# Result write-back ring of the expert phase widened from two slots to four, its Pool/ScalarE handshake reworked, and the routing placement step moved within the first FFN pass on VectorE

A Trainium2 kernel in raw Bass, reviewed for correctness before it was run.

## The reference

~~~python
import numpy as np
import jax
import jax.numpy as jnp
def _softmax(x, axis=-1):
    return jax.nn.softmax(x, axis=axis)
def _gelu(x):
    return jax.nn.gelu(x, approximate=True)
def _silu(x):
    return jax.nn.silu(x)
def _sigmoid(x):
    return jax.nn.sigmoid(x)
def _layernorm(x, axis=-1, eps=1e-05):
    m = jnp.mean(x, axis=axis, keepdims=True)
    v = jnp.var(x, axis=axis, keepdims=True)
    return (x - m) / jnp.sqrt(v + eps)
def _scatter_add(tgt, idx, src, axis=0):
    return tgt.at[idx].add(src)
def _segment_sum(src, seg, n):
    return jax.ops.segment_sum(src, seg, n)
kernel_name = 'mk_macaron_d1_jaxref_r8_043eac'
def setup_inputs(seed: int=0):
    np.random.seed(seed)
    _w = jnp.asarray
    def _L0_attn_setup():
        import jax, jax.numpy as jnp
        import numpy as np
        from jax import lax
        N_EMBD = 128
        N_HEAD = 16
        HEAD_DIM = N_EMBD // N_HEAD
        EPS = 1e-06
        B, T = (4, 256)
        def _feature_map(x):
            return jax.nn.elu(x) + 1.0
        key = jax.random.key(seed)
        ks = jax.random.split(key, 5)
        scale = 1.0 / np.sqrt(N_EMBD)
        return {'x': jax.random.normal(ks[0], (B, T, N_EMBD), jnp.float32), 'W_attn': jax.random.normal(ks[1], (N_EMBD, 3 * N_EMBD), jnp.float32) * scale, 'b_attn': jax.random.normal(ks[2], (3 * N_EMBD,), jnp.float32) * 0.01, 'W_proj': jax.random.normal(ks[3], (N_EMBD, N_EMBD), jnp.float32) * scale, 'b_proj': jax.random.normal(ks[4], (N_EMBD,), jnp.float32) * 0.01}
    _L0_attn_in = _L0_attn_setup()
    def _L0_ffn_setup():
        import jax, jax.numpy as jnp
        import numpy as np
        B, S = (4, 64)
        H = 128
        I = 352
        E = 8
        K = 2
        IS = 176
        key = jax.random.key(seed)
        ks = jax.random.split(key, 8)
        def init(k, shape, fan_in):
            return (jax.random.normal(k, shape, jnp.float32) / np.sqrt(fan_in)).astype(jnp.float32)
        return {'hidden_states': jax.random.normal(ks[0], (B, S, H), jnp.float32), 'gate_w': init(ks[1], (H, E), H), 'Wg': init(ks[2], (E, H, I), H), 'Wu': init(ks[3], (E, H, I), H), 'Wd': init(ks[4], (E, I, H), I), 'Sg': init(ks[5], (H, IS), H), 'Su': init(ks[6], (H, IS), H), 'Sd': init(ks[7], (IS, H), IS)}
    _L0_ffn_in = _L0_ffn_setup()
    _d = {'L0_attn_x': _L0_attn_in['x'], 'L0_attn_W_attn': _L0_attn_in['W_attn'], 'L0_attn_b_attn': _L0_attn_in['b_attn'], 'L0_attn_W_proj': _L0_attn_in['W_proj'], 'L0_attn_b_proj': _L0_attn_in['b_proj'], 'L0_ffn_gate_w': _L0_ffn_in['gate_w'], 'L0_ffn_Wg': _L0_ffn_in['Wg'], 'L0_ffn_Wu': _L0_ffn_in['Wu'], 'L0_ffn_Wd': _L0_ffn_in['Wd'], 'L0_ffn_Sg': _L0_ffn_in['Sg'], 'L0_ffn_Su': _L0_ffn_in['Su'], 'L0_ffn_Sd': _L0_ffn_in['Sd']}
    _x0 = _d['L0_attn_x']
    _d['L0_attn_x'] = jax.random.normal(jax.random.fold_in(jax.random.key(seed), 1), (32, 256, 128), dtype=_x0.dtype)
    del _x0
    return _d
def reference(L0_attn_x, L0_attn_W_attn, L0_attn_b_attn, L0_attn_W_proj, L0_attn_b_proj, L0_ffn_gate_w, L0_ffn_Wg, L0_ffn_Wu, L0_ffn_Wd, L0_ffn_Sg, L0_ffn_Su, L0_ffn_Sd):
    def _L0_attn_ref(x, W_attn, b_attn, W_proj, b_proj):
        import jax, jax.numpy as jnp
        import numpy as np
        from jax import lax
        N_EMBD = 128
        N_HEAD = 16
        HEAD_DIM = N_EMBD // N_HEAD
        EPS = 1e-06
        B, T = (4, 256)
        def _feature_map(x):
            return jax.nn.elu(x) + 1.0
        Bb, Tt, C = x.shape
        qkv = x @ W_attn + b_attn
        q, k, v = jnp.split(qkv, 3, axis=-1)
        def to_heads(t):
            return t.reshape(Bb, Tt, N_HEAD, HEAD_DIM).transpose(1, 0, 2, 3)
        q = _feature_map(to_heads(q))
        k = _feature_map(to_heads(k))
        v = to_heads(v)
        def step(carry, inp):
            kv, ksum = carry
            qt, kt, vt = inp
            kv = kv + kt[..., :, None] * vt[..., None, :]
            ksum = ksum + kt
            num = jnp.einsum('bhi,bhij->bhj', qt, kv)
            den = jnp.einsum('bhi,bhi->bh', qt, ksum)[..., None] + EPS
            return ((kv, ksum), num / den)
        init = (jnp.zeros((Bb, N_HEAD, HEAD_DIM, HEAD_DIM), x.dtype), jnp.zeros((Bb, N_HEAD, HEAD_DIM), x.dtype))
        _, y = lax.scan(step, init, (q, k, v))
        y = y.transpose(1, 0, 2, 3).reshape(Bb, Tt, C)
        return y @ W_proj + b_proj
    def _L0_ffn_ref(hidden_states, gate_w, Wg, Wu, Wd, Sg, Su, Sd):
        import jax, jax.numpy as jnp
        import numpy as np
        B, S = (4, 64)
        H = 128
        I = 352
        E = 8
        K = 2
        IS = 176
        b, s, h = hidden_states.shape
        x = hidden_states.reshape(-1, h)
        T = x.shape[0]
        logits = x @ gate_w
        top_v, top_i = jax.lax.top_k(logits, K)
        top_p = jax.nn.softmax(top_v, axis=-1)
        combine = jnp.zeros((T, E), x.dtype).at[jnp.arange(T)[:, None], top_i].add(top_p)
        g = jnp.einsum('th,ehi->tei', x, Wg)
        u = jnp.einsum('th,ehi->tei', x, Wu)
        d = jnp.einsum('tei,eih->teh', jax.nn.silu(g) * u, Wd)
        expert_out = jnp.einsum('te,teh->th', combine, d)
        shared = jax.nn.silu(x @ Sg) * (x @ Su) @ Sd
        return (expert_out + shared).reshape(b, s, h)
    x = L0_attn_x
    x = x + 0.5 * _L0_ffn_ref(_layernorm(x, axis=-1), L0_ffn_gate_w, L0_ffn_Wg, L0_ffn_Wu, L0_ffn_Wd, L0_ffn_Sg, L0_ffn_Su, L0_ffn_Sd)
    x = x + _L0_attn_ref(_layernorm(x, axis=-1), L0_attn_W_attn, L0_attn_b_attn, L0_attn_W_proj, L0_attn_b_proj)
    x = x + 0.5 * _L0_ffn_ref(_layernorm(x, axis=-1), L0_ffn_gate_w, L0_ffn_Wg, L0_ffn_Wu, L0_ffn_Wd, L0_ffn_Sg, L0_ffn_Su, L0_ffn_Sd)
    return x
_drawn_inputs = setup_inputs
def setup_inputs(seed=0):
    import zlib
    import numpy as np
    out = dict(_drawn_inputs(seed))
    spreads = {}
    factors = {'L0_attn_b_attn': 3.526, 'L0_attn_b_proj': 3.795}
    for name, (base, spread) in spreads.items():
        noise = np.random.default_rng([zlib.crc32(name.encode()), seed]).standard_normal(out[name].shape)
        drawn = base * np.exp(spread * noise) if base else spread * noise
        out[name] = jnp.asarray(drawn.astype(out[name].dtype))
    for name, factor in factors.items():
        out[name] = (out[name] * factor).astype(out[name].dtype)
    return out
~~~

## The kernel before

This version passed the check below.

Parts that the change does not touch are left out, as marked.

~~~python
import math
from contextlib import ExitStack
import concourse.bass as bass
from concourse import mybir
F32, F16, I32, U32 = mybir.dt.float32, mybir.dt.float16, mybir.dt.int32, mybir.dt.uint32
ALU = mybir.AluOpType
ACT = mybir.ActivationFunctionType
AX = mybir.AxisListType
P = 128
D = 128
E = 8
K = 2
FI = 352
FS = 176
B, S = 32, 256
T = B * S
TILE = P
NJ = 4
GT = NJ * TILE
NG = T // GT
HEADS, HD = 16, 8
BLK = 256
HALVES = BLK // P
NBLK = T * K // BLK + E
NC = 3
FP = NC * P
SC = 2
UNITS = SC
SW = FS // SC
REGION = T + BLK
ROWS = E * REGION + E * BLK
WORDS = 130
NOTOK = float(1 << 20)
SX, SWT, SH, SY, SBIAS = 10, 8, 2, 4, 10
SF = SX + SWT
ONE_ROW = 32
KAPPA = 1.0 / 0.3755206739412637 ** 2
R1, R2 = -3.3344031124410334, 4.997372853377801
EPS_LN, EPS_DEN = 1e-5, 1e-6
VD = HD + 1
KVW = HEADS * HD * VD
PHASES = 5
LAST = 4
XE = 4
PASS = 2 * XE
ROWS_AHEAD = 4
def macaron(nc, x, w_attn, b_attn, w_proj, b_proj, gate_w, wg, wu, wd, sg, su, sd, out):
    ctx = ExitStack()
    with ctx:
        def sb(name, shape, dt=F32):
            return ctx.enter_context(nc.sbuf_tensor(name, shape, dt))
        def ps(name, shape, dt=F32):
            return ctx.enter_context(nc.psum_tensor(name, shape, dt))
        def sem(name):
            return ctx.enter_context(nc.semaphore(name))
        routed = nc.dram_tensor("routed_rows", (ROWS, WORDS), F32).ap()
        result = nc.dram_tensor("expert_results", (K * T, D), F32).ap()
        X = sb("X", [P, T // P * D])
        PR = sb("PR", [P, NG * NJ * K])
        WGU = sb("WGU", [P, 2, 2 * E * FP], F16)
        WG, WU = WGU[:, :, 0:E * FP], WGU[:, :, E * FP:2 * E * FP]
        WD = sb("WD", [P, 2, E * NC * D], F16)
        GW = sb("GW", [P, 2, E], F16)
        SGW = sb("SGW", [P, 2, FS], F16)
        SUW = sb("SUW", [P, 2, FS], F16)
        SDW = sb("SDW", [P, 2, SC * D], F16)
        AW = sb("AW", [P, 2, 3 * D], F16)
        PW = sb("PW", [P, 2, D], F16)
        WSIZE = E * NC * D
# ... lines 70 to 122 left out
        cum = sb("cum", [P, E])
        past = sb("past", [P, NBLK, E])
        eb = sb("eb", [P, NBLK])
        startb = sb("startb", [P, NBLK])
        rowf = sb("rowf", [P, NBLK])
        row_i = sb("row_i", [P, NBLK], I32)
        exp_i = sb("exp_i", [P, NBLK + 2], I32)
        xe = [sb(f"xe{v}", [P, HALVES, WORDS]) for v in range(XE)]
        eT = [sb(f"eT{u}", [P, 2, BLK], F16) for u in range(2)]
        esil = [sb(f"esil{u}", [P, NC * BLK]) for u in range(2)]
        eh32 = [sb(f"eh32{u}", [P, NC * BLK]) for u in range(2)]
        ehT = [sb(f"ehT{u}", [P, 2, NC, BLK], F16) for u in range(2)]
        ey = [sb(f"ey{u}", [P, HALVES, D]) for u in range(2)]
        places = sb("places", [P, NBLK * HALVES])
        eidx = [sb(f"eidx{u}", [P, HALVES], U32) for u in range(2)]
        carrier = sb("carrier", [P, 2])
        ticket = sb("ticket", [P, ROWS_AHEAD])
        Y = [reused("p (j k d) -> p j k d", j=NJ, k=K, d=D) for u in range(2)]
        YL = [space[:, u * K * GT:(u + 1) * K * GT].rearrange("p (j k d) -> p j k d", j=NJ, k=K) for u in range(LAST)]
        xa = sb("xa", [P, 2, NJ, D], F16)
        xaT = sb("xaT", [P, 2, GT], F16)
        expo = sb("expo", [P, 2, 2, 2 * D])
        qk = sb("qk", [P, 2, 2, 2 * D])
        val = sb("val", [P, 2, 2, HEADS, VD])
        kv = reused("p (q a w) -> p q a w", q=2, a=2, w=KVW)
        num = reused("p (j h v) -> p j h v", j=NJ, h=HEADS, v=VD)
        rden = sb("rden", [P, NJ, HEADS])
        y32 = reused("p (j d) -> p j d", j=NJ, d=D)
        yaT = sb("yaT", [P, 2, GT], F16)
        is_row = sb("is_row", [P, 2])
        ffn = [0]
        PSUM = ps("PSUM", [P, 8 * 512])
        def bank(n, m=1):
            return PSUM[:, 512 * n:512 * (n + m)]
        PT = bank(0).bitcast(F16)
        PL = [bank(1), bank(5)]
        PG = [bank(3), bank(4)]
        PS = [[(bank(2), bank(4)), (bank(3), bank(5))], [(bank(3), bank(4)), (bank(3), bank(4))]]
        HIDDEN = [bank(4, 2)[0:SW, :].rearrange("p (c t) -> p c t", c=SC),
                  bank(1, 2)[0:SW, :].rearrange("p (c t) -> p c t", c=SC)]
        PQKV = bank(3, 2).rearrange("p (a c) -> p a c", a=2)
        PT32 = bank(0)
        PXN = bank(7).rearrange("p (j d) -> p j d", j=NJ)
        POS = [bank(6), bank(2)]
        KV0 = (3 * 512 - KVW) // 2
        PKV = bank(5, 3)[:, KV0:KV0 + KVW]
        PE_T = bank(7).bitcast(F16)
        PE_Y = bank(6)
        s_small_weights, s_first_tokens, s_tokens = sem("s_small_weights"), sem("s_first_tokens"), sem("s_tokens")
        s_filled, s_constants, s_weights_low, s_weights_high = sem("s_filled"), sem("s_constants"), sem("s_weights_low"), sem("s_weights_high")
        s_expert_weights, s_bias_zeroed = [sem(f"s_expert_weights{w}") for w in range(3)], sem("s_bias_zeroed")
        s_phase = sem("s_phase")
        s_gates_high, s_gates_low = sem("s_gates_high"), sem("s_gates_low")
        s_norm_high, s_norm_low, s_norm_turned, s_xT = sem("s_norm_high"), sem("s_norm_low"), sem("s_norm_turned"), sem("s_xT")
        s_logits, s_chosen, s_positions, s_placed_rows = sem("s_logits"), sem("s_chosen"), sem("s_positions"), sem("s_placed_rows")
        s_margin, s_tanh = sem("s_margin"), sem("s_tanh")
        s_shared_gates, s_shared_ups, s_shared_silu, s_shared_hidden, s_shared_high, s_shared_low, s_shared_out, s_shared_added = (
            sem("s_shared_gates"), sem("s_shared_ups"), sem("s_shared_silu"), sem("s_shared_hidden"), sem("s_shared_high"), sem("s_shared_low"), sem("s_shared_out"), sem("s_shared_added"))
        s_scattered = [sem(f"s_scattered{v}") for v in range(ROWS_AHEAD)]
        s_row_words, s_second_tokens = sem("s_row_words"), sem("s_second_tokens")
        s_row_ends, s_padded, s_tables = sem("s_row_ends"), sem("s_padded"), sem("s_tables")
        s_block_rows = [sem(f"s_block_rows{v}") for v in range(XE)]
        s_block_turned, s_block_T, s_block_products, s_block_silu, s_block_hidden, s_block_high, s_block_low, s_block_out, s_block_results, s_block_places = (
            sem("s_block_turned"), sem("s_block_T"), sem("s_block_products"), sem("s_block_silu"), sem("s_block_hidden"), sem("s_block_high"), sem("s_block_low"),
            sem("s_block_out"), sem("s_block_results"), sem("s_block_places"))
        s_carrier = sem("s_carrier")
        s_ticket = sem("s_ticket")
        s_results = [sem("s_results0"), sem("s_results1")]
        s_Y = [sem("s_Y0"), sem("s_Y1")]
        s_YL = [sem(f"s_YL{u}") for u in range(LAST)]
        s_combined, s_weighed, s_deviations = sem("s_combined"), sem("s_weighed"), sem("s_deviations")
        s_attn_high, s_attn_low, s_attn_turned, s_xaT = sem("s_attn_high"), sem("s_attn_low"), sem("s_attn_turned"), sem("s_xaT")
        s_qkv_products, s_qkv_parts, s_features, s_outer, s_running_sums, s_sums_read = (
            sem("s_qkv_products"), sem("s_qkv_parts"), sem("s_features"), sem("s_outer"), sem("s_running_sums"), sem("s_sums_read"))
        s_y, s_y_high, s_y_turned, s_yaT, s_projected, s_attention_added = (
            sem("s_y"), sem("s_y_high"), sem("s_y_turned"), sem("s_yaT"), sem("s_projected"), sem("s_attention_added"))
        s_stored = sem("s_stored")
        def wait(eng, s, v):
            if not isinstance(v, int) or v > 0:
                eng.wait_ge(s, v)
        def phase_end(eng, n):
# ... lines 204 to 213 left out
        def fours(eng, first, last, step):
# ... lines 215 to 219 left out
            for n in range(last - XE, last):
                step(n, n % XE)
        def eights(eng, first, step, ring):
            for n in range(first, first + XE):
                step(n, (n - first) % ring)
# ... lines 225 to 238 left out
            step(-2, 0, False, False, True, False)
            step(-1, 1, False, True, True, False)
            step(0, 0, True, True, True, False)
            with eng.Fori(0, (NG - 4) // 2) as i:
                step(i * 2 + 1, 1, True, True, True, True)
                step(i * 2 + 2, 0, True, True, True, True)
            step(NG - 3, 1, True, True, True, True)
            step(NG - 2, 0, True, True, False, True)
            step(NG - 1, 1, True, False, False, True)
            step(NG, 0, False, False, False, True)
        def scattered(f, v):
            return 16 * K * NJ * (NG // ROWS_AHEAD + (NG // 2 if f and v < 2 else 0))
        def known(g):
            return 1 if g == 0 else 4 if g < 4 else 8 + (g - 4) // 4 * 4
        def weight_parts(w, b):
            if not isinstance(w, int) or w < 2:
                src = space[:, bass.ds(w * WSIZE + b * 2 * FI, 2 * FI)].rearrange("p (e i) -> p e i", e=2)
                return [([WGU[:, a, bass.ds(w * (E * FP) + b * 2 * FP, 2 * FP)].rearrange("p (e i) -> p e i", e=2)[:, :, 0:FI]
                          for a in range(2)], src)]
            v, e, q = expert_w[2].rearrange("p (e c h) -> p e c h", e=E, c=NC), slice(2 * b, 2 * b + 2), FI - 2 * P
            d = [WD[:, a, :].rearrange("p (e c h) -> p e c h", e=E, c=NC) for a in range(2)]
            return [([x[:, e, 0:NC - 1, :] for x in d], v[:, e, 0:NC - 1, :]), ([x[0:q, e, NC - 1, :] for x in d], v[0:q, e, NC - 1, :])]
        def cols(n, width, at=0, size=None):
            return bass.ds(n * width + at, width if size is None else size)
        def X3(n):
            return X[:, cols(n, GT)].rearrange("p (j d) -> p j d", j=NJ)
        block = ctx.enter_context(nc.Block())
        @block.sync
        def _(sp):
# ... lines 268 to 294 left out
            def pads(f):
                wait(sp, s_row_ends, f + 1)
                ends = nc.values_load_multi_w_load_instructions(base_i[0:1, :], engines=[sp.engine], min_val=0,
                                                                max_val=(E - 1) * REGION + T,
# ... lines 299 to 303 left out
            def load_block(f):
                def step(n, v):
# ... lines 306 to 309 left out
                    m = n - f * NBLK
                    wait(sp, s_block_T, n - (XE - 1))
                    wait(sp, s_block_places, n - (XE - 1))
                    if isinstance(m, int) and m < XE:
                        at = first_rows[m]
# ... lines 315 to 318 left out
                return step
            def results(g):
                return result[bass.ds(g * (GT * K), GT * K), :].rearrange("(p j k) d -> p j k d", p=P, k=K)
            def load_results(g, u):
                wait(sp, s_combined, g - 1)
                sp.dma_start(Y[u], results(g)).then_inc(s_Y[u], 16)
            def load_last(g, u):
                sp.dma_start(YL[u], results(g)).then_inc(s_YL[u], 16)
            sp.wait_ge(s_filled, 1)
            for e in range(E):
                sp.dma_start(routed[E * REGION + e * BLK:E * REGION + (e + 1) * BLK, :].rearrange("(p h) w -> p h w", p=P),
                             pad_rows[:, :, :]).then_inc(s_padded, 16)
            for f in range(2):
                pads(f)
                sp.wait_ge(s_tables, f + 1)
                first_rows = [sp.value_load(row_i[0:1, m:m + 1], min_val=0, max_val=ROWS - BLK) for m in range(XE)]
                sp.drain().then_inc(s_phase, 1)
                for v in range(ROWS_AHEAD):
                    sp.wait_ge(s_scattered[v], scattered(f, v))
                eights(sp, f * NBLK, load_block(f), XE)
                sp.drain().then_inc(s_phase, 1)
                for u in range(2):
                    sp.wait_ge(s_results[u], 16 * HALVES * (NBLK // 2 - u) * (f + 1))
                if f == 0:
                    pairs(sp, 0, NG, load_results)
            def store(g):
                sp.wait_ge(s_combined, g + (NG + 1))
                sp.dma_start(out[bass.ds(g * GT, GT), :].rearrange("(j p) d -> p j d", p=P), X3(g)).then_inc(s_stored, 16)
            for u in range(LAST):
                load_last(u, u)
            with sp.Fori(0, NG // LAST - 1) as i:
                for u in range(LAST):
                    store(i * LAST + u)
                    load_last(i * LAST + (LAST + u), u)
            for u in range(LAST):
# ... lines 354 to 356 left out
        def _(pool):
# ... lines 358 to 393 left out
            for v in range(ROWS_AHEAD):
                pool.iota(row[v][:, :, WORDS - 2], [[K, NJ]], base=(v if v < 3 else v - ROWS_AHEAD) * K * GT, channel_multiplier=K * NJ,
                          allow_small_or_imprecise_dtypes=True)
            pool.drain().then_inc(s_constants, 1)
            def scatter(n, u):
                pool.wait_ge(s_placed_rows, n + 1)
                pool.wait_ge(s_row_words, n + 1)
                pool.tensor_tensor(ticket[:, u:u + 1], ones32[:, 0:1], ones32[:, 0:1], ALU.mult).then_inc(s_ticket, 1)
                for k in range(K):
                    for j in range(NJ):
                        pool.indirect_dma_start(routed, bass.IndirectOffsetOnAxis(ap=idx[u][:, k, j:j + 1], axis=0),
                                                row[u][:, j, :], None).then_inc(s_scattered[u], 16)
            def results(n, u):
                if isinstance(n, int) and n in (NBLK - 1, 2 * NBLK - 1):
                    pool.drain().then_inc(s_carrier, 1)
                    return
                pool.wait_ge(s_block_results, n + 1)
                pool.tensor_tensor(carrier[:, u:u + 1], ones32[:, 0:1], ones32[:, 0:1], ALU.mult).then_inc(s_carrier, 1)
                for h in range(HALVES):
                    pool.indirect_dma_start(result, bass.IndirectOffsetOnAxis(ap=eidx[u][:, h:h + 1], axis=0),
                                            ey[u][:, h, :], None, bounds_check=K * T - 1, oob_is_err=False
                                            ).then_inc(s_results[u], 16)
            def low(n, dst, slot, high, s_high, s_low):
                pool.wait_ge(s_high, n + 1)
                pool.tensor_tensor(dst, xn[:, slot, :, :], high, ALU.subtract).then_inc(s_low, 1)
            def outer(m, q, a):
                pool.wait_ge(s_features, m * 2 + (q + 1))
                k4 = qk[:, q, a, D:2 * D].rearrange("p (h j i) -> p h j i", h=HEADS, j=1).to_broadcast([P, HEADS, VD, HD])
                v4 = val[:, q, a, :, :].rearrange("p h (j i) -> p h j i", i=1).to_broadcast([P, HEADS, VD, HD])
                pool.tensor_tensor(kv[:, q, a, :].rearrange("p (h j i) -> p h j i", h=HEADS, j=VD), k4, v4, ALU.mult
                                   ).then_inc(s_outer, 1)
            def combine(g, u):
# ... lines 426 to 432 left out
            for f in range(2):
# ... lines 434 to 436 left out
                else:
                    def step(m, u, route, attend, ready, settle):
# ... lines 439 to 443 left out
                        if attend:
                            outer(m + 1, 1, 1)
                        if ready and not (isinstance(m, int) and m in (-2, NG - 3)):
                            combine(m + 3, 1 - u)
                        if route:
                            row_low(m + NG, u)
                        if ready:
                            outer(m + 2, 0, 0)
                            outer(m + 2, 0, 1)
                        if settle:
                            scatter(m + (NG - 1), 1 - u)
                    for q in range(2):
                        pool.memset(val[:, q, :, :, HD:VD], 1.0)
                    streams_of(pool, step)
                for v in range(ROWS_AHEAD):
                    pool.wait_ge(s_scattered[v], scattered(f, v))
                phase_end(pool, 2 * f + 1)
                eights(pool, f * NBLK, results, 2)
                for u in range(2):
                    pool.wait_ge(s_results[u], 16 * HALVES * (NBLK // 2 - u) * (f + 1))
                phase_end(pool, 2 * f + 2)
        @block.scalar
        def _(act):
            def part(dst, src):
                return act.activation(dst, src, ACT.Copy, scale=float(2 ** SWT))
            def expert_weights(w, b):
                if not isinstance(w, int):
                    for q in range(2):
                        act.wait_ge(s_expert_weights[q], 16)
                else:
                    act.wait_ge(s_expert_weights[2], 16 * NC)
                for dst, src in weight_parts(w, b):
# ... lines 476 to 483 left out
            def norm_first(g, v, known):
                act.wait_ge(s_deviations, known)
                wait(act, s_norm_low, g)
                normalize(PXN, v, g)
            def high_first(g, v):
                wait(act, s_scattered[v], (g - v) * (16 * K * NJ // ROWS_AHEAD))
                act.activation(row[v][:, :, 0:D // 2].bitcast(F16), PXN, ACT.Copy).then_inc(s_norm_high, 1)
            def norm(n, u, g):
                act.wait_ge(s_deviations, g + (NG + 3))
                normalize(xn[:, 0, :, :], 0, g)
            def high(n, u, g):
                act.wait_ge(s_scattered[u], (g - u) * (16 * K * NJ // 2) + 16 * K * NJ * NG // ROWS_AHEAD)
                act.activation(row[u][:, :, 0:D // 2].bitcast(F16), xn[:, 0, :, :], ACT.Copy).then_inc(s_norm_high, 1)
            def evacuate(n, u):
                act.wait_ge(s_norm_turned, n + 1)
                act.activation(xT[u][:, :, :], PT[:, :].rearrange("p (a t) -> p a t", a=2), ACT.Copy).then_inc(s_xT, 1)
            def shared_silu(n, c):
                act.wait_ge(s_shared_gates, n * UNITS + (c + 1))
                act.activation(ssil[:, c, :], PS[ffn[0]][c][0][0:SW, :], ACT.Silu,
                               scale=2.0 ** -(SX + SWT)).then_inc(s_shared_silu, 1)
            def shared_high(n):
                act.wait_ge(s_shared_hidden, n * UNITS + UNITS)
                wait(act, s_shared_out, n)
                act.activation(shT[:, 0, :, :], HIDDEN[ffn[0]], ACT.Copy).then_inc(s_shared_high, 1)
            def tanh(n):
                act.wait_ge(s_margin, n + 1)
# ... lines 510 to 525 left out
            def norm_high(m):
                act.wait_ge(s_deviations, m + (NG + 1))
                normalize(xn[:, 1, :, :], 1, m)
                act.activation(xa[:, 0, :, :], xn[:, 1, :, :], ACT.Copy).then_inc(s_attn_high, 1)
            def norm_evacuate(m):
                act.wait_ge(s_attn_turned, m + 1)
                act.activation(xaT[:, :, :], PT[:, :].rearrange("p (a t) -> p a t", a=2), ACT.Copy).then_inc(s_xaT, 1)
            def features(m, q):
                act.wait_ge(s_qkv_products, m * NJ + (2 * q + 2))
# ... lines 535 to 546 left out
            def weigh_last(g, u):
                act.wait_ge(s_YL[u], (g - u) * (16 // LAST) + 16)
                for j in range(NJ):
                    last = act.activation(YL[u][:, j, 1, :], YL[u][:, j, 1, :], ACT.Copy,
                                          scale=PR[:, cols(g, NJ * K, j * K + 1, 1)])
                last.then_inc(s_weighed, 1)
            def residual(m):
                act.activation(X[:, bass.ds((m + 1) * GT - GT, GT)], POS[1], ACT.Copy, scale=2.0 ** -(SY + SWT)).then_inc(s_attention_added, 1)
            def y_high(m):
                act.wait_ge(s_y_turned, m + 1)
                act.activation(yaT[:, 0, :], PT32[:, :], ACT.Copy, scale=float(2 ** SY)).then_inc(s_y_high, 1)
            def silu(n, u):
                act.wait_ge(s_block_products, n + 1)
                act.activation(esil[u][:, :], PSUM[:, 1536 * u:1536 * u + 768], ACT.Silu,
                               scale=2.0 ** -(SX + SWT)).then_inc(s_block_silu, 1)
            def hi(n, u):
                act.wait_ge(s_block_hidden, n + 1)
                act.activation(ehT[u][:, 0, :, :], eh32[u][:, :].rearrange("p (c t) -> p c t", c=NC), ACT.Copy
                               ).then_inc(s_block_high, 1)
            def results(n, u):
                act.wait_ge(s_block_out, n + 1)
                wait(act, s_results[u], res_value(n, u))
                wait(act, s_carrier, n - 1)
                act.activation(eidx[u][:, :], places[:, cols(n - ffn[0] * NBLK, HALVES)], ACT.Copy)
                act.activation(ey[u][:, :, :], PE_Y[:, 0:BLK].rearrange("p (h d) -> p h d", h=HALVES), ACT.Copy,
                               scale=0.5 * 2.0 ** -(SH + SWT)).then_inc(s_block_results, 1)
            def res_value(n, u):
                return (n - u) * (16 * HALVES // 2) - 16 * HALVES * u * ffn[0]
            def experts(f):
                n0, n1 = f * NBLK, (f + 1) * NBLK
                def step(n, u):
                    silu(n, u)
                    hi(n - 1, 1 - u)
                    results(n - 2, u)
                silu(n0, 0)
                silu(n0 + 1, 1)
                hi(n0, 0)
                step(n0 + 2, 0)
                step(n0 + 3, 1)
                with act.Fori(0, (NBLK - 6) // PASS) as i:
                    for b in range(PASS):
                        step(i * PASS + (n0 + 4 + b), b % 2)
                for n in range(n0 + 4 + (NBLK - 6) // PASS * PASS, n1 - 1):
                    step(n, (n - n0) % 2)
                hi(n1 - 2, 0)
                results(n1 - 3, 1)
                results(n1 - 2, 0)
                act.drain().then_inc(s_block_silu, 1)
                act.drain().then_inc(s_block_high, 1)
                act.drain().then_inc(s_block_results, 1)
            def attention_weights():
                o = E + 2 * FS
                for w, n in ((AW, 3 * D), (PW, D)):
                    part(w[:, 0, :], small_w[:, o:o + n])
                    o += n
                act.activation(bias[:, :], bias_f[:, :], ACT.Copy, scale=2.0 ** SBIAS).then_inc(s_weights_high, 1)
            def first_ffn(n, v, i=None, b=None):
                u = v % 2
                edge = isinstance(n, int)
                shared_silu(n, 0)
                if edge and n == 0:
                    words(0, 0, 0)
                shared_silu(n, 1)
# ... lines 610 to 684 left out
        def _(pe):
# ... lines 686 to 694 left out
            def transposes(n, u, m=None, ready=False):
                pe.wait_ge(s_norm_low, n + 1)
                if m is None:
                    wait(pe, s_xT, n)
                elif ready:
                    pe.wait_ge(s_xaT, m + 3)
# ... lines 701 to 703 left out
            def logits(n, u, read=0):
                pe.wait_ge(s_xT, n + 1)
                if ffn[0] == 0:
                    wait(pe, s_placed_rows, n)
                else:
                    pe.wait_ge(s_placed_rows, n)
# ... lines 710 to 725 left out
            def gates(n, u):
                wait(pe, s_shared_silu, n * UNITS)
                for c in range(UNITS):
                    w = slice(c * SW, (c + 1) * SW)
                    product(PS[0][c][0][0:SW, :], [SGW[:, 0, w], SGW[:, 1, w]], [xT[u][:, a, :] for a in range(2)]
                            ).then_inc(s_shared_gates, 1)
            def ups(n, u):
                wait(pe, s_shared_low, n)
                for c in range(UNITS):
                    w = slice(c * SW, (c + 1) * SW)
                    product(PS[0][c][1][0:SW, :], [SUW[:, 0, w], SUW[:, 1, w]], [xT[u][:, a, :] for a in range(2)]
                            ).then_inc(s_shared_ups, 1)
            def positions(n, read=0):
                pe.wait_ge(s_chosen, n + 1)
                wait(pe, s_sums_read, read)
                pos = PL[ffn[0]][:, 64:64 + (NJ + 1) * E]
                ch = chosen[:, :, :].rearrange("p j e -> p (j e)")
# ... lines 743 to 747 left out
            def down(n, m=None):
                pe.wait_ge(s_shared_low, n + 1)
                if m is None:
                    wait(pe, s_shared_added, n)
                else:
                    pe.wait_ge(s_attention_added, m + 1)
# ... lines 754 to 760 left out
            def attention_transposes(m):
# ... lines 762 to 764 left out
                else:
                    wait(pe, s_xaT, m)
                transpose_group(lambda part, j: xa[:, part, j, :], s_attn_turned)
            def qkv_products(m, q, a):
                j = 2 * q + a
                if q == 0:
# ... lines 771 to 773 left out
                    else:
                        wait(pe, s_qkv_parts, m * 2)
                        wait(pe, s_features, m * 2)
                else:
                    pe.wait_ge(s_qkv_parts, m * 2 + 1)
# ... lines 779 to 783 left out
            def running_sums(m, q, a):
                j = 2 * q + a
                pe.wait_ge(s_outer, m * NJ + (j + 1))
                wait(pe, s_sums_read, m * NJ + j)
                for lo, hi in ((0, 512 - KV0), (512 - KV0, 1024 - KV0), (1024 - KV0, KVW)):
                    mm = pe.matmul(PKV[:, lo:hi], upto[:, :], kv[:, q, a, lo:hi], start=True, stop=(a == 0))
# ... lines 790 to 801 left out
            def project(m):
                if not isinstance(m, int) or m > 1:
                    pe.wait_ge(s_shared_added, m + (NG - 1))
                else:
                    wait(pe, s_attention_added, m)
                pe.matmul(POS[1], rows_p[:, :], bias[:, 3 * D:4 * D].rearrange("p (j d) -> p j d", j=1).to_broadcast([P, NJ, D]),
                          start=True, stop=False)
# ... lines 809 to 815 left out
            def block_transposes(n, v):
                pe.wait_ge(s_block_rows[v], (n - v) * (16 // XE) + 16)
                wait(pe, s_block_T, n)
                for part in range(2):
                    for h in range(HALVES):
# ... lines 821 to 829 left out
            def block_gate_up(n, u, e, ahead=None, v=0):
                pe.wait_ge(s_block_T, n + 1)
                wait(pe, s_block_hidden, n - 1)
                for W, o in ((WG, 0), (WU, NC * BLK)):
                    if o and ahead is not None:
# ... lines 835 to 840 left out
            def block_down(n, u, e):
                pe.wait_ge(s_block_low, n + 1)
                wait(pe, s_block_results, n)
                for h in range(HALVES):
                    t = slice(h * P, (h + 1) * P)
# ... lines 846 to 959 left out
        def _(dve):
# ... lines 961 to 980 left out
            def deviations(count, first=0, last=2):
# ... lines 982 to 1002 left out
                dve.scalar_tensor_tensor(out=shift[:, q, :], in0=mv[:, q, :, 0], scalar=-1.0, in1=y, op0=ALU.mult,
                                         op1=ALU.mult).then_inc(s_deviations, count)
            def choose(n, u, g):
                wait(dve, s_row_words, n)
                dve.wait_ge(s_logits, n + 1)
                dve.tensor_reduce(lg[:, :, :], PL[ffn[0]][:, 0:NJ * 2 * E].rearrange("p (j b e) -> p j e b", j=NJ, b=2), AX.X, ALU.add)
# ... lines 1009 to 1020 left out
                dve.drain()
                dve.tensor_tensor(chosen[:, :, :], pick[:, 0, :, :], pick[:, 1, :, :], ALU.add).then_inc(s_chosen, 1)
            def place(n, u, g):
                dve.wait_ge(s_positions, n + 1)
                pos = PL[ffn[0]][:, 64:64 + (NJ + 1) * E].rearrange("p (j e) -> p j e", j=NJ + 1)
                bj = base[:, :].rearrange("p (j e) -> p j e", j=1).to_broadcast([P, NJ, E])
                dve.tensor_tensor(posb[:, :, :], pos[:, 0:NJ, :], bj, ALU.add)
                dve.drain()
                dve.tensor_tensor(base[:, :], base[:, :], pos[:, NJ, :], ALU.add)
                pb = posb[:, :, :].rearrange("p (k j) e -> p k j e", k=1).to_broadcast([P, K, NJ, E])
                dve.tensor_tensor(pk[:, :, :, :], pick[:, :, :, :], pb, ALU.mult)
                dve.drain()
                wait(dve, s_ticket, n - 1 if ffn[0] else n - 2)
                dve.tensor_reduce(idx[u][:, :, :], pk[:, :, :, :], AX.X, ALU.max).then_inc(s_placed_rows, 1)
            def shared(n, c):
                dve.wait_ge(s_shared_silu, n * UNITS + (c + 1))
                dve.wait_ge(s_shared_ups, n * UNITS + (c + 1))
                dve.scalar_tensor_tensor(out=HIDDEN[ffn[0]][:, c, :], in0=PS[ffn[0]][c][1][0:SW, :], scalar=2.0 ** (SH - SX - SWT),
                                         in1=ssil[:, c, :], op0=ALU.mult, op1=ALU.mult).then_inc(s_shared_hidden, 1)
            def shared_low(n):
                dve.wait_ge(s_shared_high, n + 1)
                low(shT[:, 1, :, :], HIDDEN[ffn[0]], shT[:, 0, :, :], 0).then_inc(s_shared_low, 1)
            def shared_add(n, g):
                dve.wait_ge(s_shared_out, n + 1)
                xg = X[:, cols(g, GT)]
                dve.scalar_tensor_tensor(out=xg, in0=POS[ffn[0]], scalar=0.5 * 2.0 ** -(SH + SWT), in1=xg,
                                         op0=ALU.mult, op1=ALU.add).then_inc(s_shared_added, 1)
            def ends():
                dve.drain()
# ... lines 1050 to 1087 left out
            def block_mult(n, u):
                dve.wait_ge(s_block_silu, n + 1)
                at = 1536 * u + NC * BLK
                dve.scalar_tensor_tensor(out=eh32[u][:, :], in0=PSUM[:, at:at + NC * BLK], scalar=2.0 ** (SH - SX - SWT),
                                         in1=esil[u][:, :], op0=ALU.mult, op1=ALU.mult).then_inc(s_block_hidden, 1)
            def block_in(n, v, m):
                dve.wait_ge(s_block_turned, n + 1)
                dve.tensor_copy(eT[v % 2][:, :, :], PE_T[:, 0:2 * BLK].rearrange("p (a t) -> p a t", a=2)).then_inc(s_block_T, 1)
                dve.scalar_tensor_tensor(out=places[:, cols(m, HALVES)], in0=xe[v][:, :, WORDS - 1], scalar=eb[:, bass.ds(m, 1)],
                                         in1=xe[v][:, :, WORDS - 2], op0=ALU.not_equal, op1=ALU.add).then_inc(s_block_places, 1)
# ... lines 1098 to 1149 left out
            def attend(m, q, a):
# ... lines 1151 to 1153 left out
                dve.tensor_tensor(prod[:, a, :].rearrange("p (h j i) -> p h j i", h=HEADS, j=VD),
                                  PKV[:, :].rearrange("p (h j i) -> p h j i", h=HEADS, j=VD), q4, ALU.mult).then_inc(s_sums_read, 1)
                dve.drain()
                dve.tensor_reduce(num[:, j, :, :], prod[:, a, :].rearrange("p (h j i) -> p h j i", h=HEADS, j=VD),
                                  AX.X, ALU.add)
            def divide(m):
# ... lines 1160 to 1164 left out
                dve.tensor_tensor(y32[:, :, :].rearrange("p j (h i) -> p j h i", h=HEADS), num[:, :, :, 0:HD],
                                  rden[:, :, :].rearrange("p j (h i) -> p j h i", i=1).to_broadcast([P, NJ, HEADS, HD]),
                                  ALU.mult).then_inc(s_y, 1)
            def y_low(m):
                dve.wait_ge(s_y_high, m + 1)
# ... lines 1170 to 1194 left out
            def first_ffn(n, v, i=None, b=None):
# ... lines 1196 to 1200 left out
                if edge and n == 1:
                    down_weights()
                if edge and n == NG - 1:
                    ends()
                    tables()
                shared(n, 0)
                shared(n, 1)
                if edge and n == 0:
                    row_low(1, 1)
                    dve.wait_ge(s_tokens, 16 * (NG - 4))
                    moments(0, 4)
                if not edge or n < NG - 1:
                    choose(n + 1, (v + 1) % 4, n + 1)
                if edge and n == 0:
                    place(1, 1, 1)
                    moments(1, 5)
                if not edge or n < NG - 2:
                    row_low(n + 2, (v + 2) % 4)
                if not edge or n > 0:
                    shared_add(n - 1, n - 1)
                if edge and n == 1:
                    moments(2, 6)
                    moments(3, 7)
                if not edge:
                    moments(b, n + 6)
                if not edge or 0 < n < NG - 1:
                    place(n + 1, (v + 1) % 4, n + 1)
                if (edge and n == 1) or b == 3:
                    deviations(4, 0, 4)
                shared_low(n)
                if not edge:
                    expert_weights(i, b, i * 4 + (b + 2))
                elif 10 <= n < 14:
                    expert_weights(2, n - 10, n)
                elif n == 14:
                    attention_weights()
            ffn[0] = 0
            moments(0, 0)
            deviations(1, 0, 1)
# ... lines 1240 to 1316 left out
_INS = ['L0_attn_x', 'L0_attn_W_attn', 'L0_attn_b_attn', 'L0_attn_W_proj', 'L0_attn_b_proj', 'L0_ffn_gate_w',
        'L0_ffn_Wg', 'L0_ffn_Wu', 'L0_ffn_Wd', 'L0_ffn_Sg', 'L0_ffn_Su', 'L0_ffn_Sd']
def kernel(**inputs):
# ... lines 1320 to 1325 left out
    for name in _INS:
# ... lines 1327 to 1330 left out
        args.append(nc.dram_tensor(f"in_{name}_dram", a.shape, _mybir.dt.from_np(a.dtype), kind="ExternalInput").ap())
    args.append(nc.dram_tensor("out_0_dram", (T, D), _mybir.dt.float32, kind="ExternalOutput").ap())
# ... lines 1333 to 1336 left out
~~~

## The change

The expert phase should let more result scatters be in flight. `ey`, `eidx`, `carrier` and `s_results` become rings of `XE` = 4, so ScalarE can refill a slot as soon as that slot's own scatter, four blocks earlier, has landed. The separate `s_carrier` handshake is dropped because each slot's DMA semaphore now says when the slot is free. In the first FFN pass `place` runs ahead of `shared_add` and the moments, so that row scatters start earlier, and one ticket distance (`n - 1`) serves both passes.

~~~diff
--- before.py
+++ after.py
@@ -131,12 +131,12 @@
         eT = [sb(f"eT{u}", [P, 2, BLK], F16) for u in range(2)]
         esil = [sb(f"esil{u}", [P, NC * BLK]) for u in range(2)]
         eh32 = [sb(f"eh32{u}", [P, NC * BLK]) for u in range(2)]
         ehT = [sb(f"ehT{u}", [P, 2, NC, BLK], F16) for u in range(2)]
-        ey = [sb(f"ey{u}", [P, HALVES, D]) for u in range(2)]
+        ey = [sb(f"ey{v}", [P, HALVES, D]) for v in range(XE)]
         places = sb("places", [P, NBLK * HALVES])
-        eidx = [sb(f"eidx{u}", [P, HALVES], U32) for u in range(2)]
-        carrier = sb("carrier", [P, 2])
+        eidx = [sb(f"eidx{v}", [P, HALVES], U32) for v in range(XE)]
+        carrier = sb("carrier", [P, XE])
         ticket = sb("ticket", [P, ROWS_AHEAD])
         Y = [reused("p (j k d) -> p j k d", j=NJ, k=K, d=D) for u in range(2)]
         YL = [space[:, u * K * GT:(u + 1) * K * GT].rearrange("p (j k d) -> p j k d", j=NJ, k=K) for u in range(LAST)]
         xa = sb("xa", [P, 2, NJ, D], F16)
@@ -184,11 +184,10 @@
         s_block_rows = [sem(f"s_block_rows{v}") for v in range(XE)]
         s_block_turned, s_block_T, s_block_products, s_block_silu, s_block_hidden, s_block_high, s_block_low, s_block_out, s_block_results, s_block_places = (
             sem("s_block_turned"), sem("s_block_T"), sem("s_block_products"), sem("s_block_silu"), sem("s_block_hidden"), sem("s_block_high"), sem("s_block_low"),
             sem("s_block_out"), sem("s_block_results"), sem("s_block_places"))
-        s_carrier = sem("s_carrier")
         s_ticket = sem("s_ticket")
-        s_results = [sem("s_results0"), sem("s_results1")]
+        s_results = [sem(f"s_results{v}") for v in range(XE)]
         s_Y = [sem("s_Y0"), sem("s_Y1")]
         s_YL = [sem(f"s_YL{u}") for u in range(LAST)]
         s_combined, s_weighed, s_deviations = sem("s_combined"), sem("s_weighed"), sem("s_deviations")
         s_attn_high, s_attn_low, s_attn_turned, s_xaT = sem("s_attn_high"), sem("s_attn_low"), sem("s_attn_turned"), sem("s_xaT")
@@ -247,8 +246,10 @@
             step(NG - 1, 1, True, False, False, True)
             step(NG, 0, False, False, False, True)
         def scattered(f, v):
             return 16 * K * NJ * (NG // ROWS_AHEAD + (NG // 2 if f and v < 2 else 0))
+        def result_count(f, v):
+            return 16 * HALVES * (NBLK // XE - (v == XE - 1)) * (f + 1)
         def known(g):
             return 1 if g == 0 else 4 if g < 4 else 8 + (g - 4) // 4 * 4
         def weight_parts(w, b):
             if not isinstance(w, int) or w < 2:
@@ -336,10 +337,10 @@
                 for v in range(ROWS_AHEAD):
                     sp.wait_ge(s_scattered[v], scattered(f, v))
                 eights(sp, f * NBLK, load_block(f), XE)
                 sp.drain().then_inc(s_phase, 1)
-                for u in range(2):
-                    sp.wait_ge(s_results[u], 16 * HALVES * (NBLK // 2 - u) * (f + 1))
+                for v in range(XE):
+                    sp.wait_ge(s_results[v], result_count(f, v))
                 if f == 0:
                     pairs(sp, 0, NG, load_results)
             def store(g):
                 sp.wait_ge(s_combined, g + (NG + 1))
@@ -404,12 +405,11 @@
                         pool.indirect_dma_start(routed, bass.IndirectOffsetOnAxis(ap=idx[u][:, k, j:j + 1], axis=0),
                                                 row[u][:, j, :], None).then_inc(s_scattered[u], 16)
             def results(n, u):
                 if isinstance(n, int) and n in (NBLK - 1, 2 * NBLK - 1):
-                    pool.drain().then_inc(s_carrier, 1)
                     return
                 pool.wait_ge(s_block_results, n + 1)
-                pool.tensor_tensor(carrier[:, u:u + 1], ones32[:, 0:1], ones32[:, 0:1], ALU.mult).then_inc(s_carrier, 1)
+                pool.tensor_tensor(carrier[:, u:u + 1], ones32[:, 0:1], ones32[:, 0:1], ALU.mult)
                 for h in range(HALVES):
                     pool.indirect_dma_start(result, bass.IndirectOffsetOnAxis(ap=eidx[u][:, h:h + 1], axis=0),
                                             ey[u][:, h, :], None, bounds_check=K * T - 1, oob_is_err=False
                                             ).then_inc(s_results[u], 16)
@@ -457,11 +457,11 @@
                     streams_of(pool, step)
                 for v in range(ROWS_AHEAD):
                     pool.wait_ge(s_scattered[v], scattered(f, v))
                 phase_end(pool, 2 * f + 1)
-                eights(pool, f * NBLK, results, 2)
-                for u in range(2):
-                    pool.wait_ge(s_results[u], 16 * HALVES * (NBLK // 2 - u) * (f + 1))
+                eights(pool, f * NBLK, results, XE)
+                for v in range(XE):
+                    pool.wait_ge(s_results[v], result_count(f, v))
                 phase_end(pool, 2 * f + 2)
         @block.scalar
         def _(act):
             def part(dst, src):
@@ -562,36 +562,36 @@
             def hi(n, u):
                 act.wait_ge(s_block_hidden, n + 1)
                 act.activation(ehT[u][:, 0, :, :], eh32[u][:, :].rearrange("p (c t) -> p c t", c=NC), ACT.Copy
                                ).then_inc(s_block_high, 1)
-            def results(n, u):
+            def results(n, v):
                 act.wait_ge(s_block_out, n + 1)
-                wait(act, s_results[u], res_value(n, u))
-                wait(act, s_carrier, n - 1)
-                act.activation(eidx[u][:, :], places[:, cols(n - ffn[0] * NBLK, HALVES)], ACT.Copy)
-                act.activation(ey[u][:, :, :], PE_Y[:, 0:BLK].rearrange("p (h d) -> p h d", h=HALVES), ACT.Copy,
+                wait(act, s_results[v], res_value(n, v))
+                act.activation(eidx[v][:, :], places[:, cols(n - ffn[0] * NBLK, HALVES)], ACT.Copy)
+                act.activation(ey[v][:, :, :], PE_Y[:, 0:BLK].rearrange("p (h d) -> p h d", h=HALVES), ACT.Copy,
                                scale=0.5 * 2.0 ** -(SH + SWT)).then_inc(s_block_results, 1)
-            def res_value(n, u):
-                return (n - u) * (16 * HALVES // 2) - 16 * HALVES * u * ffn[0]
+            def res_value(n, v):
+                return (n - v) * (16 * HALVES // XE) - 16 * HALVES * (v == XE - 1) * ffn[0]
             def experts(f):
                 n0, n1 = f * NBLK, (f + 1) * NBLK
-                def step(n, u):
+                def step(n, v):
+                    u = v % 2
                     silu(n, u)
                     hi(n - 1, 1 - u)
-                    results(n - 2, u)
+                    results(n - 2, (v + 2) % XE)
                 silu(n0, 0)
                 silu(n0 + 1, 1)
                 hi(n0, 0)
-                step(n0 + 2, 0)
-                step(n0 + 3, 1)
+                step(n0 + 2, 2)
+                step(n0 + 3, 3)
                 with act.Fori(0, (NBLK - 6) // PASS) as i:
                     for b in range(PASS):
-                        step(i * PASS + (n0 + 4 + b), b % 2)
+                        step(i * PASS + (n0 + 4 + b), b % XE)
                 for n in range(n0 + 4 + (NBLK - 6) // PASS * PASS, n1 - 1):
-                    step(n, (n - n0) % 2)
+                    step(n, (n - n0) % XE)
                 hi(n1 - 2, 0)
                 results(n1 - 3, 1)
-                results(n1 - 2, 0)
+                results(n1 - 2, 2)
                 act.drain().then_inc(s_block_silu, 1)
                 act.drain().then_inc(s_block_high, 1)
                 act.drain().then_inc(s_block_results, 1)
             def attention_weights():
@@ -1029,9 +1029,9 @@
                 dve.tensor_tensor(base[:, :], base[:, :], pos[:, NJ, :], ALU.add)
                 pb = posb[:, :, :].rearrange("p (k j) e -> p k j e", k=1).to_broadcast([P, K, NJ, E])
                 dve.tensor_tensor(pk[:, :, :, :], pick[:, :, :, :], pb, ALU.mult)
                 dve.drain()
-                wait(dve, s_ticket, n - 1 if ffn[0] else n - 2)
+                wait(dve, s_ticket, n - 1)
                 dve.tensor_reduce(idx[u][:, :, :], pk[:, :, :, :], AX.X, ALU.max).then_inc(s_placed_rows, 1)
             def shared(n, c):
                 dve.wait_ge(s_shared_silu, n * UNITS + (c + 1))
                 dve.wait_ge(s_shared_ups, n * UNITS + (c + 1))
@@ -1215,17 +1215,17 @@
                     place(1, 1, 1)
                     moments(1, 5)
                 if not edge or n < NG - 2:
                     row_low(n + 2, (v + 2) % 4)
+                if not edge or 0 < n < NG - 1:
+                    place(n + 1, (v + 1) % 4, n + 1)
                 if not edge or n > 0:
                     shared_add(n - 1, n - 1)
                 if edge and n == 1:
                     moments(2, 6)
                     moments(3, 7)
                 if not edge:
                     moments(b, n + 6)
-                if not edge or 0 < n < NG - 1:
-                    place(n + 1, (v + 1) % 4, n + 1)
                 if (edge and n == 1) or b == 3:
                     deviations(4, 0, 4)
                 shared_low(n)
                 if not edge:
~~~

## The check

The check is the build for the chip, then a run in the instruction-level simulator with its race detector on. The run must end, and the outputs must be finite and agree with the reference within bounds. The ways it can end:

A. it passes
B. a data race: two accesses to the same memory (SBUF, PSUM or DRAM) that nothing orders, a PSUM bank conflict among them
C. a semaphore race: a wait that different increments can meet, or an increment or clear that is not ordered with a wait and can change what the wait sees
D. deadlock or hang: instructions wait on each other for ever, whether the build finds the cycle, the simulator stops, or the run times out
E. NaN or inf turns up in an output or on the way
F. wrong values: finite, but they differ from the reference by more than the check allows
G. a read of memory that was never written or still holds another tile's data, or an access out of bounds
H. the build refuses the kernel: no space, an operand or instruction that the hardware rules do not allow, or a check of the builder such as low-precision accumulation
I. the chip stops the program with an error

## The review, before the run

**Ring arithmetic.** NBLK = 72 and XE = 4, and the last block of each pass sends nothing.
- Slots 0 to 2 carry 18 blocks and slot 3 carries 17, at 32 counts per block. `result_count(0, v)` is therefore 576, 576, 576, 544, which is right, and it doubles for f = 1.
- `res_value`: n=4, v=0 gives 32. n=72, v=0 gives 576. n=75, v=3 gives 576 − 32 = 544. Each value equals everything issued so far on that semaphore, so no partial completion can meet the wait.

**ScalarE slots.** `step(n0 + 2, 2)` calls `results(n0, 0)`. The loop uses `b % XE` from n0+4. The tail runs n0+68 to n0+70 with v = 0, 1, 2. The closing calls use 69→1 and 70→2. All agree with Pool's `eights(..., XE)`, since 72 and PASS are multiples of 4. The parity `u = v % 2` still drives `silu` and `hi`.

**`ey` and `eidx` reuse.** ScalarE waits `s_results[v]` for block n−4 before rewriting either one. The old `s_carrier >= n - 1` proved only carrier n−2, which precedes that block's DMAs, so the DMA semaphore already protected these buffers. Safe. `s_block_results` still reaches 72 per pass through the final drain.

**`place` moved.** In trip n, `place(n+1)` needs `positions(n+1)`, which needs `choose(n+1)`, already issued.
- The overtaken `shared_add(n-1)` feeds `down(n)`. That also needs `shared_low(n)`, which came after `place` in the old order too, so no cycle appears.
- `s_ticket >= n` needs scatter n−1. Its placement and row words are finished before `choose(n+1)` completes.
- `moments` now runs directly into `deviations`, but startup already has `moments(0, 0)` followed by `deviations(1, 0, 1)`.
- PL[0] is bank 1 and POS[0] is bank 6. Their PE writers wait on `s_placed_rows` and `s_shared_added` explicitly.

**Space.** `ey` adds 2 KiB per partition. The full budget is not visible, so a small risk remains. The semaphore count rises by one and stays near 90.

**`carrier`, least trusted.** Pool still writes `carrier[:, u:u + 1]` for every block it sends, but the instruction now increments nothing.
- Before, carrier n raised `s_carrier` to n+1. ScalarE's `results(n+2)` waited for exactly that value, and Pool's next write of the column followed `s_block_results`. The rewrite was closed by completion.
- Now carrier 0 and carrier 4 write the same column. Between them Pool issues indirect DMAs and waits, with no `pool.drain()` and no semaphore carrying carrier 0's completion.
- The only path back is `s_results[0]`, from DMAs issued after carrier 0. Issue order behind an engine instruction does not establish that the instruction's write has finished. The Trainium skill, "PSUM — Partial Sum Buffer", draws this line between dispatch and completion and tells authors to put the increment on the producing instruction.
- Widening the ring moves the conflict from n+2 to n+4 but adds no ordering edge.
- The kernel treats same-engine hazards strictly elsewhere. DVE drains before rewriting `base`, and `prod` has two slots. `ticket`, the twin of `carrier`, keeps its increment and its wait.
- The old `s_carrier` wait was redundant for data and exact for this overwrite, which suggests it was there for that purpose.

The counter-argument is that Pool executes in order and each core rewrites its own partitions, so the value is harmless. A detector that accepts same-engine write order, or counts DMA issue as following completion, would let it through. No visible line settles which rule applies.

**Numerics.** Values and scales are unchanged.

A 37%, B 48%, C 4%, D 4%, E 1%, F 2%, G 1%, H 3%, I 0%.

Forecast: B.

## The result

The version failed with a data race.

~~~text
RaceCondition: Single-core race (core 0)
WRITE(carrier) without proper synchronization with prior op WRITE(carrier) which is Pool instruction #178, but this WRITE is only synchronized with Pool instructions through #177.
Prior Instruction I-1393 :  PL TensorTensor wait:S[s_block_results]>=1 out=[dt.float32@carrier_set:[[4, 128], [1, 1]]] in=[dt.float32@ones32_set:[[128, 128], [1, 1]], dt.float32@ones32_set:[[128, 128], [1, 1]]] op=AluOpType.mult 
Current Instruction I-1434 :  PL TensorTensor wait:S[s_block_results]>=R[Pool_tmp_1431] out=[dt.float32@carrier_set:[[4, 128], [1, 1]]] in=[dt.float32@ones32_set:[[128, 128], [1, 1]], dt.float32@ones32_set:[[128, 128], [1, 1]]] op=AluOpType.mult 
~~~

## The repair

A later version passed the same check. Against the failing version:

~~~diff
--- before.py
+++ after.py
@@ -179,18 +179,19 @@
         s_shared_gates, s_shared_ups, s_shared_silu, s_shared_hidden, s_shared_high, s_shared_low, s_shared_out, s_shared_added = (
             sem("s_shared_gates"), sem("s_shared_ups"), sem("s_shared_silu"), sem("s_shared_hidden"), sem("s_shared_high"), sem("s_shared_low"), sem("s_shared_out"), sem("s_shared_added"))
         s_scattered = [sem(f"s_scattered{v}") for v in range(ROWS_AHEAD)]
         s_row_words, s_second_tokens = sem("s_row_words"), sem("s_second_tokens")
         s_row_ends, s_padded, s_tables = sem("s_row_ends"), sem("s_padded"), sem("s_tables")
         s_block_rows = [sem(f"s_block_rows{v}") for v in range(XE)]
         s_block_turned, s_block_T, s_block_products, s_block_silu, s_block_hidden, s_block_high, s_block_low, s_block_out, s_block_results, s_block_places = (
             sem("s_block_turned"), sem("s_block_T"), sem("s_block_products"), sem("s_block_silu"), sem("s_block_hidden"), sem("s_block_high"), sem("s_block_low"),
             sem("s_block_out"), sem("s_block_results"), sem("s_block_places"))
+        s_carrier = sem("s_carrier")
         s_ticket = sem("s_ticket")
         s_results = [sem(f"s_results{v}") for v in range(XE)]
         s_Y = [sem("s_Y0"), sem("s_Y1")]
         s_YL = [sem(f"s_YL{u}") for u in range(LAST)]
         s_combined, s_weighed, s_deviations = sem("s_combined"), sem("s_weighed"), sem("s_deviations")
         s_attn_high, s_attn_low, s_attn_turned, s_xaT = sem("s_attn_high"), sem("s_attn_low"), sem("s_attn_turned"), sem("s_xaT")
         s_qkv_products, s_qkv_parts, s_features, s_outer, s_running_sums, s_sums_read = (
             sem("s_qkv_products"), sem("s_qkv_parts"), sem("s_features"), sem("s_outer"), sem("s_running_sums"), sem("s_sums_read"))
         s_y, s_y_high, s_y_turned, s_yaT, s_projected, s_attention_added = (
@@ -390,31 +391,33 @@
                       allow_small_or_imprecise_dtypes=True)
             pool.iota(block_no[:, :], [[1, NBLK]], base=0, channel_multiplier=0,
                       allow_small_or_imprecise_dtypes=True)
             pool.iota(region0[:, :], [[REGION, E]], base=0, channel_multiplier=0,
                       allow_small_or_imprecise_dtypes=True)
             for v in range(ROWS_AHEAD):
                 pool.iota(row[v][:, :, WORDS - 2], [[K, NJ]], base=(v if v < 3 else v - ROWS_AHEAD) * K * GT, channel_multiplier=K * NJ,
                           allow_small_or_imprecise_dtypes=True)
             pool.drain().then_inc(s_constants, 1)
+            pool.drain().then_inc(s_carrier, XE)
             def scatter(n, u):
                 pool.wait_ge(s_placed_rows, n + 1)
                 pool.wait_ge(s_row_words, n + 1)
                 pool.tensor_tensor(ticket[:, u:u + 1], ones32[:, 0:1], ones32[:, 0:1], ALU.mult).then_inc(s_ticket, 1)
                 for k in range(K):
                     for j in range(NJ):
                         pool.indirect_dma_start(routed, bass.IndirectOffsetOnAxis(ap=idx[u][:, k, j:j + 1], axis=0),
                                                 row[u][:, j, :], None).then_inc(s_scattered[u], 16)
             def results(n, u):
                 if isinstance(n, int) and n in (NBLK - 1, 2 * NBLK - 1):
+                    pool.drain().then_inc(s_carrier, 1)
                     return
                 pool.wait_ge(s_block_results, n + 1)
-                pool.tensor_tensor(carrier[:, u:u + 1], ones32[:, 0:1], ones32[:, 0:1], ALU.mult)
+                pool.tensor_tensor(carrier[:, u:u + 1], ones32[:, 0:1], ones32[:, 0:1], ALU.mult).then_inc(s_carrier, 1)
                 for h in range(HALVES):
                     pool.indirect_dma_start(result, bass.IndirectOffsetOnAxis(ap=eidx[u][:, h:h + 1], axis=0),
                                             ey[u][:, h, :], None, bounds_check=K * T - 1, oob_is_err=False
                                             ).then_inc(s_results[u], 16)
             def low(n, dst, slot, high, s_high, s_low):
                 pool.wait_ge(s_high, n + 1)
                 pool.tensor_tensor(dst, xn[:, slot, :, :], high, ALU.subtract).then_inc(s_low, 1)
             def outer(m, q, a):
                 pool.wait_ge(s_features, m * 2 + (q + 1))
@@ -560,18 +563,19 @@
                 act.activation(esil[u][:, :], PSUM[:, 1536 * u:1536 * u + 768], ACT.Silu,
                                scale=2.0 ** -(SX + SWT)).then_inc(s_block_silu, 1)
             def hi(n, u):
                 act.wait_ge(s_block_hidden, n + 1)
                 act.activation(ehT[u][:, 0, :, :], eh32[u][:, :].rearrange("p (c t) -> p c t", c=NC), ACT.Copy
                                ).then_inc(s_block_high, 1)
             def results(n, v):
                 act.wait_ge(s_block_out, n + 1)
                 wait(act, s_results[v], res_value(n, v))
+                act.wait_ge(s_carrier, n + (XE - 3))
                 act.activation(eidx[v][:, :], places[:, cols(n - ffn[0] * NBLK, HALVES)], ACT.Copy)
                 act.activation(ey[v][:, :, :], PE_Y[:, 0:BLK].rearrange("p (h d) -> p h d", h=HALVES), ACT.Copy,
                                scale=0.5 * 2.0 ** -(SH + SWT)).then_inc(s_block_results, 1)
             def res_value(n, v):
                 return (n - v) * (16 * HALVES // XE) - 16 * HALVES * (v == XE - 1) * ffn[0]
             def experts(f):
                 n0, n1 = f * NBLK, (f + 1) * NBLK
                 def step(n, v):
                     u = v % 2
~~~

## Which parts matter

Each of these was run through the same check:

- only the part of the repair at lines 188 to 188 (from `s_ticket = sem("s_ticket")`) of the failing version: failed with a data race, as before
- the repair without its part at lines 399 to 399 (from `def scatter(n, u):`) of the failing version: deadlocked ("DeadlockException: Deadlock detected! / simulate(): machine quiescent with 12 timeline(s) still parked — deadlock: /   core 0 I-11156: parked on SemWait { wait: SyncWait { sync_type: semaphore, id: 150, ant_name: Some("s_block_high"), wait_mode: sem_ge_reg, wait_value: None, wait_reg: Some("DVE_tmp_11121") }, receive_overhead_ns: 7 }")
- the repair without its part at lines 409 to 411 (from `return`) of the failing version: deadlocked ("DeadlockException: Deadlock detected! / simulate(): machine quiescent with 8 timeline(s) still parked — deadlock: /   core 0 I-11231: parked on SemWait { wait: SyncWait { sync_type: semaphore, id: 150, ant_name: Some("s_block_high"), wait_mode: sem_ge_reg, wait_value: None, wait_reg: Some("DVE_tmp_11177") }, receive_overhead_ns: 7 }")
- the repair without its part at lines 569 to 569 (from `act.activation(eidx[v][:, :], places[:, cols(n - ffn[0] * NBLK, HALVES`) of the failing version: failed with a data race, as before

## Why

**The fault.** The change leaves this Pool instruction in `results` with no increment:

`pool.tensor_tensor(carrier[:, u:u + 1], ones32[:, 0:1], ones32[:, 0:1], ALU.mult)`

It also removes `s_carrier` and ScalarE's wait on it. `carrier` has `XE` = 4 columns and Pool calls `eights(pool, f * NBLK, results, XE)`. Block 0 therefore writes column 0, and by the slot arithmetic block 4 is the next to write it.

The message fits this. The prior write waits for `s_block_results` >= 1, which is `n + 1` for block 0. The current write waits for a register value, so it lies in a loop. By the ring, block 4 is the first such block to reach column 0. The loop header is left out and the message prints no column offset, so that trip number is arithmetic and was not read from the tool.

**What did not order the pair.** Pool's `wait_ge(s_block_results, 5)` follows ScalarE's `results(4, 0)`. That call waits for `s_results[0]` >= 32, which comes from the scatters Pool issued after carrier 0. The checker still credits Pool only through #177, while carrier 0 is #178. So neither Pool's program order nor the completion of scatters issued later counted as completion of the carrier write.

In the version before, carrier n raised `s_carrier` to n+1. `wait(act, s_carrier, n - 1)` in `results(n+2)` required that value before ScalarE released Pool to rewrite the column.

**The repair.** `s_carrier` starts at `XE` = 4 and every carrier write adds one, so carrier n brings it to n+5. The drain at the skipped last block adds one too, which keeps the count in step over both passes. ScalarE then waits `act.wait_ge(s_carrier, n + (XE - 3))`, that is n+1, which carrier n−4 provides. ScalarE's later activation raises `s_block_results` to n+1, and Pool waits for that before carrier n. The edge runs Pool, ScalarE, Pool, at exactly the ring distance.

**What the part runs decide.**
- The declaration alone still races.
- Without ScalarE's wait (line 569) the race returns although the increments are there. That wait closes the edge.
- Without the initial drain the run deadlocks. In `results(0)` ScalarE's wait for `s_carrier` >= 1 stands before the activation that raises `s_block_results`. Pool's wait for `s_block_results` >= 1 stands before the carrier write that raises `s_carrier`. Each waits for the other.
- Without the part at 409 to 411 the run also deadlocks. `s_carrier` stays at 4, so blocks 0 to 3 pass and `results(4)` asks for 5, which nothing raises.
- In both deadlocks the printed waiter is VectorE on `s_block_high`. That fits ScalarE having stopped before a later `hi`.

The starting value of 4 keeps the waited value positive for every block. `wait(act, s_carrier, n - 3)` without the initial drain is not a plain substitute: `wait` skips a value that is not positive when it is a Python integer, but ScalarE's loop reaches `results` first with block 2, where a register would hold -1 (not run). The drain at the last block was not removed on its own.

The repair orders the two writes by completion, so it removes the reported race and does not hide it. The four-slot `ey`, `eidx` and `s_results`, the moved `place` and the ticket distance `n - 1` are all kept in the version that passed, so they do not cause the failure by themselves.

**Not settled.** How the checker arrives at #177 is not shown, nor whether a plain `pool.drain()` before the carrier write would satisfy it (not run).

## On a chip

No harm is visible: in the printed lines `carrier` is never read, and each write stores the product of the same `ones32` column, so either order would leave the same bytes as long as `ones32` is constant (its setup is left out). The Trainium skill, "GPSIMD Engine Reference", says Pool instructions are not a barrier between cores but that each core serves its own 16 partitions, and both writes cover the same partitions. On that evidence only the checker objects; no chip run is shown.

## The review in hindsight

The review chose B and named the place exactly. The step that decided it was "Between them Pool issues indirect DMAs and waits, with no `pool.drain()` and no semaphore carrying carrier 0's completion", followed by tracing the only path back, `s_results[0]`, to DMAs issued after carrier 0. The report matches that pair, with block 0's wait of 1 as the prior write.

Two further readings held. The removed `s_carrier` wait was redundant for `ey` and `eidx` but exact for the carrier overwrite. Also, `ticket` kept its increment and wait while `carrier` lost both. The ring counts and the moved `place`, called safe, survive unchanged in the repaired version.

The 37% left for A came from an open question, whether the checker accepts same-engine order or DMA completion. The review said that no visible line settled it. Only the run did.

## What to carry to other kernels

When a semaphore is dropped because another one already protects the data, list every buffer whose rewrite the old one ordered, including dummy targets that nothing reads. Widening a ring moves a reuse further away but adds no ordering: find the semaphore that carries the completion of the previous write to the same slot. For this pair of writes, in this check, neither order on one engine nor the completion of a DMA issued after an instruction stood for completion of that instruction. When a handshake is put back, count its starting value and its distance together, since leaving out the starting value or the increments here ended in deadlock.
